# A change to a kernel

A Trainium2 kernel in Tile for eight cores. Each change is traced through the code before it is run; then its result is given, and at the end why.

## The inputs

From the reference program:

~~~python
kernel_name = 'mk_decoder_postln_d1_seqx_r4_c9a954'
~~~

The reference program's inputs, by name, type and shape, before any split over the cores:

~~~text
x: bfloat16 [32, 128, 512]
ctx_2048: bfloat16 [32, 128, 512]
L0_attn_in_proj_w: bfloat16 [2192, 512]
L0_attn_conv_w: bfloat16 [1152, 4]
L0_attn_conv_b: bfloat16 [1152]
L0_attn_dt_bias: bfloat16 [16]
L0_attn_A_log: bfloat16 [16]
L0_attn_D: bfloat16 [16]
L0_attn_norm_w: bfloat16 [1024]
L0_attn_out_proj_w: bfloat16 [512, 1024]
L0_xattn_Wq: bfloat16 [512, 512]
L0_xattn_bq: bfloat16 [512]
L0_xattn_Wk: bfloat16 [512, 512]
L0_xattn_bk: bfloat16 [512]
L0_xattn_Wv: bfloat16 [512, 512]
L0_xattn_bv: bfloat16 [512]
L0_xattn_Wo: bfloat16 [512, 512]
L0_xattn_bo: bfloat16 [512]
L0_ffn_w_gate: bfloat16 [2048, 512]
L0_ffn_w_up: bfloat16 [2048, 512]
L0_ffn_w_down: bfloat16 [512, 2048]
~~~

## The kernel

This version passes the check below.

~~~python
import numpy as np
import ml_dtypes
import concourse.bass as bass
import concourse.tile as tile
from concourse import mybir
F32 = mybir.dt.float32
BF = mybir.dt.bfloat16
F16 = mybir.dt.float16
ALU = mybir.AluOpType
ACT = mybir.ActivationFunctionType
AX = mybir.AxisListType
ALL = ("core_a", "core_b", "hbm")
RG = [list(range(8))]
MAGIC = 12582912.0
HMAGIC = 1536.0
BMAGIC = 192.0
BIG = -1.0e30
def input_shard_spec():
    return {
        "x": (ALL, None, None),
        "ctx_2048": (ALL, None, None),
        "L0_attn_out_proj_w": (ALL, None),
        "L0_xattn_Wq": (ALL, None),
        "L0_xattn_Wk": (ALL, None),
        "L0_xattn_Wv": (ALL, None),
        "L0_xattn_Wo": (ALL, None),
        "L0_ffn_w_gate": (ALL, None),
        "L0_ffn_w_up": (ALL, None),
        "L0_ffn_w_down": (ALL, None),
    }
def _consts():
    p = np.arange(128)
    t = p % 8
    tri = (p[:, None] > p[None, :]).astype(float)
    caus = (p[:, None] <= p[None, :]).astype(float)
    e0 = np.zeros((128, 128))
    e0[0] = 1
    oneh = np.zeros((128, 128))
    mrow = np.zeros((128, 128))
    sel = np.zeros((128, 16, 128))
    for j in range(4):
        for r in range(8):
            oneh[32 * j + r] = t == r
            mrow[32 * j + r] = np.where(t != r, BIG, 0.0)
            sel[32 * j + 16 + r] = (t == r)[None, :]
        for b in range(16):
            sel[32 * j + b, b, :] = 1
    mxc = np.zeros((128, 4, 16))
    for r in range(8):
        mxc[:, :, r] = np.where(t != r, BIG, 0.0)[:, None]
    parts = dict(tri=tri, caus=caus, e0=e0, oneh=oneh, mrow=mrow, mxc=mxc.reshape(128, 64), sel=sel.reshape(128, 2048))
    return parts
def merge(a, b, na, nb):
    pa = pb = 0
    la = lb = True
    while la or lb:
        if la and (not lb or pa * nb <= pb * na):
            try:
                next(a)
            except StopIteration:
                la = False
            pa += 1
        else:
            try:
                next(b)
            except StopIteration:
                lb = False
            pb += 1
def chain(*gens):
    for g in gens:
        yield from g
def kernel(tc, ins, outs):
    nc = tc.nc
    out = outs[0]
    X = {k.replace("L0_", ""): v[tuple(slice(None) for _ in v.shape)] for k, v in ins.items()}
    from contextlib import ExitStack
    with ExitStack() as es:
        cp = es.enter_context(tc.tile_pool(name="consts", bufs=1, side="left"))
        wp = es.enter_context(tc.tile_pool(name="weights", bufs=1, side="left"))
        sp = es.enter_context(tc.tile_pool(name="small", bufs=4, side="left"))
        esL, esR = ExitStack(), ExitStack()
        lp = esL.enter_context(tc.tile_pool(name="early1", bufs=1, side="left"))
        ap = es.enter_context(tc.tile_pool(name="acts", bufs=1, side="right"))
        mp = esR.enter_context(tc.tile_pool(name="early2", bufs=1, side="right"))
        ppA = es.enter_context(tc.tile_pool(name="psA", bufs=2, space=bass.MemoryType.PSUM))
        ppB = es.enter_context(tc.tile_pool(name="psB", bufs=2, space=bass.MemoryType.PSUM))
        def psA(dt=F32):
            return ppA.tile([128, 2, 512 if dt == F32 else 1024], dt, tag="psA", name="psA")
        def psB(dt=F32):
            return ppB.tile([128, 2, 512 if dt == F32 else 1024], dt, tag="psB", name="psB")
        ident = cp.tile([128, 128], BF, name="ident")
        idc = nc.inline_tensor(np.eye(128).astype(ml_dtypes.bfloat16), name="c_ident")
        nc.scalar.dma_start(out=ident[:], in_=idc[:, :])
        xs = mp.tile([128, 4, 512], BF, name="xs")
        nc.sync.dma_start(out=xs[:], in_=X["x"].rearrange("b p d -> p b d"))
        W = X["attn_in_proj_w"]
        wb = lp.tile([128, 512], BF, name="wb")
        nc.scalar.dma_start(out=wb[:], in_=W[2048:2176, :])
        wdt = lp.tile([16, 512], BF, name="wdt")
        nc.scalar.dma_start(out=wdt[:], in_=W[2176:2192, :])
        wst = {}
        def load_w(g):
            w_ = lp.tile([128, 4, 512], BF, name="wst", bufs=2)
            nc.sync.dma_start(out=w_[:], in_=W[g * 512 : g * 512 + 512, :].rearrange("(m p) d -> p m d", p=128))
            wst[g] = w_
        load_w(2)
        load_w(3)
        cs = _consts()
        names = list(cs)
        allc = np.concatenate([cs[n] for n in names], axis=1).astype(ml_dtypes.bfloat16)
        ch = nc.inline_tensor(allc, name="c_all")
        ctile = cp.tile([128, allc.shape[1]], BF, name="ctile")
        convw = lp.tile([128, 9, 4], BF, name="convw")
        nc.scalar.dma_start(out=convw[:], in_=X["attn_conv_w"].rearrange("(m p) k -> p m k", p=128))
        K, o = {}, 0
        for n in names:
            K[n] = ctile[:, o : o + cs[n].shape[1]]
            o += cs[n].shape[1]
        def bcast(name, n):
            t_ = cp.tile([128, n], BF, name=name)
            nc.gpsimd.dma_start(out=t_[:], in_=X[name].unsqueeze(0).to_broadcast([128, n]))
            return t_
        dtb = bcast("attn_dt_bias", 16)
        alog = bcast("attn_A_log", 16)
        Dv = bcast("attn_D", 16)
        convb = lp.tile([128, 1024], BF, name="convb")
        nc.vector.memset(convb[:], 0.0)
        nc.scalar.dma_start(out=convb[0:1, :], in_=X["attn_conv_b"][0:1024].unsqueeze(0))
        cbbc = cp.tile([64, 2], BF, name="cbbc")
        nc.scalar.dma_start(out=cbbc[:], in_=X["attn_conv_b"][1024:1152].rearrange("(a p) -> p a", p=64))
        wout_n = lp.tile([64, 1024], BF, name="wout_n")
        nc.sync.dma_start(out=wout_n[:], in_=X["attn_out_proj_w"][:, :])
        nw = cp.tile([128, 8], BF, name="nw")
        nc.sync.dma_start(out=nw[:], in_=X["attn_norm_w"].rearrange("(m p) -> p m", p=128))
        wqkv_n = lp.tile([64, 3, 512], BF, name="wqkv_n")
        for i, n in enumerate(["Wq", "Wk", "Wv"]):
            nc.sync.dma_start(out=wqkv_n[:, i, :], in_=X["xattn_" + n][:, :])
        wo_n = lp.tile([64, 512], BF, name="wo_n")
        nc.sync.dma_start(out=wo_n[:], in_=X["xattn_Wo"][:, :])
        nc.scalar.dma_start(out=ctile[:], in_=ch[:, :])
        wf_n = lp.tile([128, 3, 1024], BF, name="wf_n")
        nc.sync.dma_start(out=wf_n[:, 0, :].rearrange("p (a d) -> p a d", a=2), in_=X["ffn_w_gate"].rearrange("(a p) d -> p a d", p=128))
        nc.sync.dma_start(out=wf_n[:, 1, :].rearrange("p (a d) -> p a d", a=2), in_=X["ffn_w_up"].rearrange("(a p) d -> p a d", p=128))
        for hf in range(2):
            nc.sync.dma_start(out=wf_n[64 * hf : 64 * hf + 64, 2, :], in_=X["ffn_w_down"][:, 1024 * hf : 1024 * hf + 1024])
        bqkv = cp.tile([16, 2, 32], BF, name="bqkv")
        bvb = cp.tile([128, 32], BF, name="bvb")
        bor = cp.tile([128, 512], BF, name="bor")
        nc.gpsimd.memset(bor[:], 0.0)
        def late_loads():
            load_w(0)
            nc.sync.dma_start(out=bvb[:], in_=X["xattn_bv"].rearrange("(h d) -> h d", h=16).unsqueeze(1).to_broadcast([16, 8, 32]))
            for i, n in enumerate(["bq", "bk"]):
                nc.sync.dma_start(out=bqkv[:, i, :], in_=X["xattn_" + n].rearrange("(h d) -> h d", h=16))
            nc.sync.dma_start(out=bor[0:1, :], in_=X["xattn_bo"].unsqueeze(0))
            load_w(1)
            cxs = lp.tile([128, 4, 512], BF, name="wst", bufs=2)
            nc.sync.dma_start(out=cxs[:], in_=X["ctx_2048"].rearrange("b p d -> p b d"))
            return cxs
        ones = cp.tile([128, 128], BF, name="ones")
        nc.vector.memset(ones[:], 1.0)
        onesf = cp.tile([128, 128], F32, name="onesf")
        nc.vector.memset(onesf[:], 1.0)
        mhalf = cp.tile([128, 4], F32, name="mhalf")
        nc.vector.memset(mhalf[:], -0.5)
        hpB = lp.tile([128, 4, 131], BF, name="hpB")
        nc.vector.memset(hpB[:, :, 0:3], 0.0)
        hpt = [lp.tile([128, 2, 4, 131], BF, name=f"hp{i}") for i in range(2)]
        for t_ in hpt:
            nc.vector.memset(t_[:, :, :, 0:3], 0.0)
        Dg = lp.tile([128, 9, 4, 128], BF, name="Dg")
        for ms in ((8, 9), (0, 4), (4, 8)):
            n = (ms[1] - ms[0]) * 4
            nc.gpsimd.affine_select(out=Dg[:, ms[0] : ms[1], :, :].rearrange("p m k c -> p (m k) c"), in_=convw[:, ms[0] : ms[1], :].rearrange("p m k -> p (m k)").unsqueeze(2).to_broadcast([128, n, 128]),
                                    pattern=[[0, n], [1, 128]], compare_op=ALU.is_equal, fill=0.0, base=0, channel_multiplier=-1)
        def transpose_act(src, dst, j, eng, ps):
            t_ = ps(BF)
            for c in range(4):
                nc.tensor.transpose(t_[:, 0, c * 128 : c * 128 + 128], src[:, c * 128 : c * 128 + 128], ident[:])
            o_ = dst[:, :, j * 128 : j * 128 + 128]
            i_ = t_[:, 0, :512].rearrange("p (c t) -> p c t", c=4)
            if eng == "a":
                nc.scalar.copy(o_, i_)
            else:
                nc.vector.tensor_copy(o_, i_)
        xT = lp.tile([128, 4, 512], BF, name="xT")
        for j in range(4):
            transpose_act(xs[:, j, :], xT, j, "av"[j % 2], psA)
        WINb = lp.tile([128, 4, 128], BF, name="WINb")
        WDT = lp.tile([128, 4, 16], BF, name="WDT")
        t_ = psB(BF)
        for c in range(4):
            nc.tensor.transpose(t_[:, 0, c * 128 : c * 128 + 128], wb[:, c * 128 : c * 128 + 128], ident[:])
        for c in range(4):
            nc.tensor.transpose(t_[:, 1, c * 16 : c * 16 + 16], wdt[:, c * 128 : c * 128 + 128], ident[:16, :16])
        nc.vector.tensor_copy(WDT[:].rearrange("p c o -> p (c o)"), t_[:, 1, :64])
        nc.scalar.copy(WINb[:].rearrange("p c o -> p (c o)"), t_[:, 0, :512])
        def win_pair(g, i, ps):
            w_ = wst[g]
            wt = lp.tile([128, 2, 4, 128], BF, name="wint", bufs=2)
            t_ = ps(BF)
            for mi in range(2):
                for c in range(4):
                    nc.tensor.transpose(t_[:, 0, mi * 512 + c * 128 : mi * 512 + c * 128 + 128], w_[:, 2 * i + mi, c * 128 : c * 128 + 128], ident[:])
            nc.scalar.copy(wt[:].rearrange("p m c o -> p (m c o)"), t_[:, 0, :])
            return wt
        def proj(w_, bank):
            for c in range(4):
                nc.tensor.matmul(bank, w_[:, c, :], xT[:, c, :], start=(c == 0), stop=(c == 3))
        Aneg = cp.tile([128, 16], F32, name="Aneg")
        nc.scalar.activation(Aneg[:], alog[:], ACT.Exp)
        nc.vector.tensor_scalar(Aneg[:], Aneg[:], -1.0, None, op0=ALU.mult)
        t_ = psA()
        for j in range(4):
            for c in range(4):
                nc.tensor.matmul(t_[:, 0, j * 16 : j * 16 + 16], xT[:, c, j * 128 : j * 128 + 128], WDT[:, c, :], start=(c == 0), stop=(c == 3))
        proj(WINb, t_[:, 1, :])
        dtt = cp.tile([128, 4, 16], F32, name="dtt")
        nc.vector.tensor_tensor(dtt[:], t_[:, 0, :64].rearrange("p (a b) -> p a b", a=4), dtb[:].unsqueeze(1).to_broadcast([128, 4, 16]), op=ALU.add)
        nc.vector.tensor_copy(hpB[:, :, 3:], t_[:, 1, :].rearrange("p (b l) -> p b l", b=4))
        za = cp.tile([128, 4, 16], F32, name="za")
        nc.scalar.activation(za[:], dtt[:], ACT.Abs)
        nc.scalar.activation(za[:], za[:], ACT.Exp, scale=-1.0)
        nc.scalar.activation(za[:], za[:], ACT.Ln, bias=1.0)
        nc.vector.tensor_scalar(dtt[:], dtt[:], 0.0, None, op0=ALU.max)
        nc.vector.tensor_tensor(dtt[:], dtt[:], za[:], op=ALU.add)
        Adt = cp.tile([128, 4, 16], F32, name="Adt")
        nc.vector.tensor_tensor(Adt[:], dtt[:], Aneg[:].unsqueeze(1).to_broadcast([128, 4, 16]), op=ALU.mult)
        hs = mp.tile([128, 4, 1024], BF, name="hs")
        def h_proj(q):
            wt = win_pair(2 + q // 2, q % 2, psB)
            t_ = psA()
            for i in range(2):
                proj(wt[:, i, :, :], t_[:, i, :])
            nc.vector.tensor_copy(hpt[q % 2][:, :, :, 3:], t_[:].rearrange("p m (b l) -> p m b l", b=4))
        def h_conv(q):
            hp = hpt[q % 2]
            t_ = psB()
            for i in range(2):
                m = 2 * q + i
                for b in range(4):
                    o_ = t_[:, i, b * 128 : b * 128 + 128]
                    for k in range(4):
                        nc.tensor.matmul(o_, hp[:, i, b, k : k + 128], Dg[:, m, k, :], start=(k == 0), stop=False)
                    nc.tensor.matmul(o_, K["e0"], convb[:, m * 128 : m * 128 + 128], start=False, stop=True)
            nc.scalar.activation(hs[:, :, q * 256 : q * 256 + 256].rearrange("p b (i c) -> p i b c", i=2), t_[:].rearrange("p i (b c) -> p i b c", b=4), ACT.Silu)
        BC = mp.tile([64, 2, 512], BF, name="BC")
        cbf = cp.tile([64, 2], F32, name="cbf")
        def bc_conv():
            t_ = psA()
            for i in range(2):
                for k in range(4):
                    nc.tensor.matmul(t_[:64, i, :], Dg[:, 8, k, i * 64 : i * 64 + 64], hpB[:, :, k : k + 128], start=(k == 0), stop=(k == 3))
            nc.vector.tensor_copy(cbf[:], cbbc[:])
            for i in range(2):
                nc.scalar.activation(BC[:, i, :], t_[:64, i, :], ACT.Silu, bias=cbf[:, i : i + 1])
        h_proj(0)
        h_proj(1)
        bc_conv()
        h_conv(0)
        cxs = late_loads()
        woutT = lp.tile([128, 8, 64], BF, name="woutT")
        wqkvT = lp.tile([128, 3, 4, 64], BF, name="wqkvT")
        woT = lp.tile([128, 4, 64], BF, name="woT")
        t_ = psA(BF)
        for m in range(8):
            nc.tensor.transpose(t_[:, 0, m * 64 : m * 64 + 64], wout_n[:, m * 128 : m * 128 + 128], ident[:64, :64])
        nc.vector.scalar_tensor_tensor(woutT[:], t_[:, 0, :512].rearrange("p (m o) -> p m o", m=8), 0.5, nw[:].unsqueeze(2).to_broadcast([128, 8, 64]), op0=ALU.mult, op1=ALU.mult)
        for i in range(3):
            for c in range(4):
                o = (i * 4 + c) * 64
                nc.tensor.transpose(t_[:, 1, o : o + 64], wqkv_n[:, i, c * 128 : c * 128 + 128], ident[:64, :64])
        nc.vector.tensor_copy(wqkvT[:].rearrange("p i c o -> p (i c o)"), t_[:, 1, :768])
        h_proj(2)
        h_conv(1)
        t_ = psA(BF)
        for m in range(4):
            nc.tensor.transpose(t_[:, 0, m * 64 : m * 64 + 64], wo_n[:, m * 128 : m * 128 + 128], ident[:64, :64])
        nc.vector.tensor_copy(woT[:].rearrange("p m o -> p (m o)"), t_[:, 0, :256])
        h_proj(3)
        h_conv(2)
        part = cp.tile([128, 4], F32, name="part")
        nc.vector.memset(part[:], 0.0)
        t_ = psA()
        for i in range(3):
            nc.scalar.activation(t_[:].rearrange("p a f -> p (a f)"), wf_n[:, i, :], ACT.Abs, accum_out=part[:, i : i + 1])
        h_conv(3)
        t_ = psA()
        nc.tensor.matmul(t_[:, 0, :4], onesf[:], part[:], start=True, stop=True)
        psum_s = cp.tile([128, 16], F32, name="psum_s")
        nc.vector.memset(psum_s[:], 0.0)
        nc.vector.tensor_copy(psum_s[:, :4], t_[:, 0, :4])
        WOUT = wp.tile([128, 8, 8, 64], BF, name="WOUT")
        WQKV = wp.tile([128, 8, 3, 4, 64], BF, name="WQKV")
        WO = wp.tile([128, 8, 4, 64], BF, name="WO")
        PSUMS = cp.tile([128, 8, 16], F32, name="PSUMS")
        DI = mp.tile([128, 16, 128], BF, name="DI")
        jobs = [(WQKV, wqkvT, "R p i c o -> S p R i c o"), (PSUMS, psum_s, "R p f -> S p R f"), (WOUT, woutT, "R p m o -> S p R m o"), (WO, woT, "R p m o -> S p R m o")]
        with tc.collective(replica_groups=RG, shared_outs=[j[0][:] for j in jobs], sems=4) as cc:
            incs = [cc.remote_dma_broadcast_einops(d[:], s_[:], remote_sem=cc.sems[i], repeat=pat) for i, (d, s_, pat) in enumerate(jobs)]
            nc.gpsimd.affine_select(out=DI[:], in_=Dv[:].unsqueeze(2).to_broadcast([128, 16, 128]), pattern=[[0, 16], [1, 128]], compare_op=ALU.is_equal, fill=0.0, base=0, channel_multiplier=-1)
            hd_, M_, YF, SQ = {}, {}, {}, {}
            def make_aT(b, i):
                aT = mp.tile([128, 8, 128], BF, name="aT", bufs=2)
                nc.gpsimd.affine_select(out=aT[:], in_=Adt[:, b, i * 8 : i * 8 + 8].unsqueeze(2).to_broadcast([128, 8, 128]), pattern=[[0, 8], [1, 128]], compare_op=ALU.is_ge, fill=0.0, base=0, channel_multiplier=-1)
                return aT
            def stage1(b):
                aT0 = make_aT(b, 0)
                aT1 = make_aT(b, 1)
                hd = mp.tile([128, 16, 64], BF, name="hd", bufs=2)
                nc.gpsimd.tensor_tensor(hd[:], hs[:, b, :].rearrange("p (h q) -> p h q", h=16), dtt[:, b, :].unsqueeze(2).to_broadcast([128, 16, 64]), op=ALU.mult)
                hd_[b] = hd
                t_ = psA()
                nc.tensor.matmul(t_[:, 0, :128], BC[:, 0, b * 128 : b * 128 + 128], BC[:, 1, b * 128 : b * 128 + 128], start=True, stop=True)
                Gm = mp.tile([128, 128], BF, name="Gm", bufs=2)
                nc.vector.tensor_tensor(Gm[:], t_[:, 0, :128], K["caus"], op=ALU.mult)
                yield
                M_[b] = []
                for aT in (aT0, aT1):
                    t_ = psA()
                    for q in range(2):
                        nc.tensor.matmul(t_[:, q, :], K["tri"], aT[:, q * 4 : q * 4 + 4, :].rearrange("p h l -> p (h l)"), start=True, stop=True)
                    E = mp.tile([128, 8, 128], BF, name="E", bufs=4)
                    nc.scalar.activation(E[:].rearrange("p h l -> p (h l)"), t_[:].rearrange("p a f -> p (a f)"), ACT.Exp)
                    nc.vector.tensor_tensor(E[:], E[:], Gm[:].unsqueeze(1).to_broadcast([128, 8, 128]), op=ALU.mult)
                    M_[b].append(E)
                    yield
            def stage2(b, ps):
                yf = mp.tile([128, 8, 128], BF, name="yf", bufs=2)
                sq = mp.tile([128, 8, 128], BF, name="sq", bufs=1)
                YF[b], SQ[b] = yf, sq
                t_ = ps()
                for m in range(8):
                    for i in range(2):
                        h = 2 * m + i
                        o = t_[64 * i : 64 * i + 64, m // 4, (m % 4) * 128 : (m % 4) * 128 + 128]
                        nc.tensor.matmul(o, hd_[b][:, h, :], M_[b][h // 8][:, h % 8, :], start=True, stop=False)
                    for i in range(2):
                        h = 2 * m + i
                        o = t_[64 * i : 64 * i + 64, m // 4, (m % 4) * 128 : (m % 4) * 128 + 128]
                        nc.tensor.matmul(o, hs[:, b, h * 64 : h * 64 + 64], DI[:, h, :], start=False, stop=True)
                    if m % 4 == 3:
                        yield
                nc.vector.tensor_tensor(yf[:], t_[:].rearrange("p a (m l) -> p (a m) l", m=4), gs[:, :, b * 128 : b * 128 + 128], op=ALU.mult)
                nc.scalar.activation(sq[:], yf[:], ACT.Square)
                yield
            def layernorm(r, o):
                st = sp.tile([128, 6], F32, name="st")
                nc.vector.bn_stats(st[:], r)
                mv = sp.tile([128, 2], F32, name="mv")
                nc.vector.bn_aggr(mv[:], st[:])
                rs = sp.tile([128, 1], F32, name="rs")
                nc.vector.tensor_scalar(rs[:], mv[:, 1:2], 1e-5, None, op0=ALU.add)
                nc.gpsimd.tensor_tensor(rs[:], rs[:], mhalf[:, 0:1], op=ALU.pow)
                nc.vector.tensor_scalar(o, r, mv[:, 0:1], rs[:], op0=ALU.subtract, op1=ALU.mult)
            x1 = ap.tile([128, 4, 512], BF, name="x1")
            x1T = ap.tile([128, 4, 512], BF, name="x1T")
            def stage3(j, ps):
                t_ = ps()
                for m in range(8):
                    nc.tensor.matmul(t_[:, 1, :], YF[j][:, m, :], WOUT[:, :, m, :], start=(m == 0), stop=(m == 7))
                for m in range(8):
                    nc.tensor.matmul(t_[:, 0, 0:1], SQ[j][:, m, :], ones[:, 0:1], start=(m == 0), stop=(m == 7))
                rsy = sp.tile([128, 1], F32, name="rsy")
                nc.vector.tensor_scalar(rsy[:], t_[:, 0, 0:1], 0.25 / 1024, 1e-6, op0=ALU.mult, op1=ALU.add)
                nc.gpsimd.tensor_tensor(rsy[:], rsy[:], mhalf[:, 0:1], op=ALU.pow)
                yield
                r = sp.tile([128, 512], F32, name="r", bufs=2)
                nc.vector.scalar_tensor_tensor(r[:], t_[:, 1, :], rsy[:], xs[:, j, :], op0=ALU.mult, op1=ALU.add)
                layernorm(r[:], x1[:, j, :])
                yield
                transpose_act(x1[:, j, :], x1T, j, "a", ps)
                yield
            gs = mp.tile([128, 8, 512], BF, name="gs")
            cT = mp.tile([128, 4, 512], BF, name="cT")
            def gates():
                for g in range(2):
                    for i in range(2):
                        wt = win_pair(g, i, psB)
                        yield
                        t_ = psB()
                        for k in range(2):
                            proj(wt[:, k, :, :], t_[:, k, :])
                        m = g * 4 + i * 2
                        th = mp.tile([128, 1024], BF, name="gth", bufs=1)
                        nc.scalar.activation(th[:], t_[:].rearrange("p a f -> p (a f)"), ACT.Tanh, scale=0.5)
                        nc.vector.scalar_tensor_tensor(gs[:, m : m + 2, :].rearrange("p a f -> p (a f)"), th[:], 1.0, t_[:].rearrange("p a f -> p (a f)"), op0=ALU.add, op1=ALU.mult)
                        yield
                for j in range(4):
                    transpose_act(cxs[:, j, :], cT, j, "a", psB)
                    yield
            merge(chain(stage1(0), stage1(1)), gates(), 6, 12)
            for i, (d, s_, pat) in enumerate(jobs):
                cc.wait_inc(cc.sems[i], incs[i], acquire=[d[:]])
        bqkvT = cp.tile([128, 2, 16], F32, name="bqkvT")
        KX = ap.tile([128, 16, 16, 8], BF, name="KX")
        QX = ap.tile([128, 16, 16, 8], BF, name="QX")
        VX = mp.tile([128, 16, 16, 8], BF, name="VX")
        VB = ap.tile([128, 4, 16, 33], BF, name="VB")
        nc.gpsimd.memset(VB[:], 1.0)
        def blkv(t_, j, blk):
            return t_[32 * j : 32 * j + 32, blk, :, :].rearrange("p h t -> p (h t)")
        def qkv(i, srcT, dst, js, ps):
            p0, p1 = 32 * js[0], 32 * js[-1] + 32
            for h8 in range(2):
                t_ = ps()
                for hh in range(8):
                    h = h8 * 8 + hh
                    for c in range(4):
                        for j in js:
                            nc.tensor.matmul(t_[32 * j : 32 * j + 32, hh // 4, (hh % 4) * 128 : (hh % 4) * 128 + 128],
                                             WQKV[:, h // 2, i, c, (h % 2) * 32 : (h % 2) * 32 + 32],
                                             srcT[:, c, j * 128 : j * 128 + 128], start=(c == 0), stop=(c == 3))
                    if hh % 4 == 3:
                        yield
                    if i == 0 and hh % 4 == 3:
                        for h in range(h8 * 8 + hh - 3, h8 * 8 + hh + 1):
                            nc.scalar.activation(dst[p0:p1, :, h, :], t_[p0:p1, hh // 4, (h % 4) * 128 : (h % 4) * 128 + 128].rearrange("p (b t) -> p b t", b=16), ACT.Identity, bias=bqkvT[p0:p1, i, h : h + 1])
                o_ = dst[p0:p1, :, h8 * 8 : h8 * 8 + 8, :].rearrange("p b h t -> p h b t")
                i_ = t_[p0:p1].rearrange("p a (h b t) -> p (a h) b t", h=4, b=16)
                if i == 1:
                    nc.vector.tensor_tensor(o_, i_, bqkvT[p0:p1, i, h8 * 8 : h8 * 8 + 8].unsqueeze(2).unsqueeze(3).to_broadcast([p1 - p0, 8, 16, 8]), op=ALU.add)
                elif i == 2:
                    nc.scalar.copy(o_, i_)
        def kproj():
            t_ = psB(BF)
            bqkv4 = cp.tile([16, 2, 4, 32], BF, name="bqkv4")
            nc.vector.tensor_copy(bqkv4[:], bqkv[:].unsqueeze(2).to_broadcast([16, 2, 4, 32]))
            for i in range(2):
                nc.tensor.transpose(t_[:, 0, i * 16 : i * 16 + 16], bqkv4[:, i, :, :].rearrange("h r d -> h (r d)"), ident[:16, :16])
            nc.vector.tensor_copy(bqkvT[:], t_[:, 0, :32].rearrange("p (a b) -> p a b", a=2))
            yield
            yield from qkv(1, cT, KX, range(4), psB)
        def vproj():
            yield from qkv(2, cT, VX, range(4), psB)
            yield
            for j2 in range(2):
                t_ = psB(BF)
                for blk in range(16):
                    for ji in range(2):
                        j = j2 * 2 + ji
                        nc.tensor.transpose(t_[:, ji, blk * 32 : blk * 32 + 32], blkv(VX, j, blk), ident[32 * j : 32 * j + 32, 32 * j : 32 * j + 32])
                nc.vector.tensor_tensor(VB[:, j2 * 2 : j2 * 2 + 2, :, 0:32], t_[:, :, :512].rearrange("p j (b d) -> p j b d", b=16), bvb[:].unsqueeze(1).unsqueeze(2).to_broadcast([128, 2, 16, 32]), op=ALU.add)
                yield
        def run(*gens):
            for _ in chain(*gens):
                pass
        def step(g, n=1):
            for _ in range(n):
                next(g, None)
        k_, v_, a0, a1 = kproj(), vproj(), stage3(0, psA), stage3(1, psA)
        run(stage2(0, psA), stage2(1, psA))
        step(k_, 3)
        step(a0)
        step(k_, 2)
        step(a1)
        run(k_)
        step(a0)
        step(v_, 2)
        step(a1)
        step(a0, 2)
        run(stage1(2))
        step(v_, 2)
        step(a1, 2)
        run(v_)
        run(stage1(3))
        wsc = cp.tile([128, 4], F32, name="wsc")
        nc.vector.tensor_reduce(wsc[:], PSUMS[:, :, :4].rearrange("p r f -> p f r"), axis=AX.X, op=ALU.add)
        nc.vector.tensor_scalar(wsc[:], wsc[:], 1.0 / (2048 * 512), 1e-5, op0=ALU.mult, op1=ALU.add)
        winv = cp.tile([128, 4], F32, name="winv")
        nc.vector.reciprocal(winv[:], wsc[:])
        wneg = cp.tile([128, 4], F32, name="wneg")
        nc.vector.tensor_scalar(wneg[:], wsc[:], -1.0, None, op0=ALU.mult)
        for i in range(3):
            f = wf_n[:, i, :]
            nc.vector.tensor_scalar(f, f, wneg[:, i : i + 1], wsc[:, i : i + 1], op0=ALU.max, op1=ALU.min)
            nc.vector.tensor_scalar(f, f, winv[:, i : i + 1], BMAGIC, op0=ALU.mult, op1=ALU.add)
            nc.vector.tensor_scalar(f, f, BMAGIC, None, op0=ALU.subtract)
        wgT = []
        for i in range(2):
            wT = mp.tile([128, 4, 256], BF, name=f"wT{i}")
            t_ = psB(BF)
            for c in range(4):
                for a in range(2):
                    o = (c * 2 + a) * 128
                    nc.tensor.transpose(t_[:, 0, o : o + 128], wf_n[:, i, a * 512 + c * 128 : a * 512 + c * 128 + 128], ident[:])
            nc.scalar.copy(wT[:].rearrange("p c o -> p (c o)"), t_[:, 0, :])
            wgT.append(wT)
        wdT = mp.tile([128, 16, 64], BF, name="wdT")
        t_ = psB(BF)
        for c in range(8):
            nc.tensor.transpose(t_[:, 0, c * 128 : c * 128 + 128], wf_n[:, 2, c * 128 : c * 128 + 128], ident[:])
        nc.vector.tensor_copy(wdT[:].rearrange("p (a c) o -> p c a o", a=2), t_[:, 0, :].rearrange("p (c a o) -> p c a o", c=8, a=2))
        esL.close()
        lw = es.enter_context(tc.tile_pool(name="ffnw", bufs=1, side="left", reuse_waits="tile"))
        WG = [lw.tile([128, 8, 4, 256], BF, name=f"WG{i}") for i in range(2)]
        WD = lw.tile([128, 8, 16, 64], BF, name="WD")
        jobs = [(WG[0], wgT[0], "R p c o -> S p R c o"), (WG[1], wgT[1], "R p c o -> S p R c o"), (WD, wdT, "R p c o -> S p R c o")]
        fcc = tc.collective(replica_groups=RG, shared_outs=[j[0][:] for j in jobs], sems=3)
        cc = fcc.__enter__()
        fincs = [(cc.sems[i], cc.remote_dma_broadcast_einops(d[:], s_[:], remote_sem=cc.sems[i], repeat=pat), d) for i, (d, s_, pat) in enumerate(jobs)]
        mx = ap.tile([128, 4, 32], BF, name="mx")
        nc.vector.tensor_copy(mx[:, :, 16:32], K["mxc"].rearrange("p (j r) -> p j r", j=4))
        aug = ap.tile([128, 128], BF, name="aug")
        A = ap.tile([128, 4, 4, 16, 8], BF, name="A")
        identh = ident[:].rearrange("p (m a t) -> p m a t", m=4, a=4)
        sel = K["sel"].rearrange("p (b t) -> p b t", b=16)
        def attn(j, ps):
            p0, p1 = 32 * j, 32 * j + 32
            for b8 in range(2):
                T = ps()
                for bi in range(8):
                    o = T[:, bi // 4, (bi % 4) * 128 : (bi % 4) * 128 + 128]
                    nc.tensor.matmul(o, K["oneh"][p0:p1, :], K["mrow"][p0:p1, :], start=True, stop=False)
                    nc.tensor.matmul(o, blkv(QX, j, b8 * 8 + bi), blkv(KX, j, b8 * 8 + bi), start=False, stop=True)
                with nc.allow_low_precision(reason="row max rounded to bf16"):
                    nc.vector.tensor_reduce(mx[:, j, b8 * 8 : b8 * 8 + 8], T[:].rearrange("p a (b g) -> p (a b) g", b=4), axis=AX.X, op=ALU.max, negate=True)
                yield
            t_ = ps(BF)
            nc.tensor.transpose(t_[p0:p1, 0, :128], mx[:, j, :], ident[:])
            nc.vector.tensor_copy(aug[p0:p1, :], t_[p0:p1, 0, :128])
            yield
            P = ap.tile([128, 16, 128], BF, name="P", bufs=2)
            for b8 in range(2):
                T = ps()
                for bi in range(8):
                    blk = b8 * 8 + bi
                    o = T[:, bi // 4, (bi % 4) * 128 : (bi % 4) * 128 + 128]
                    nc.tensor.matmul(o, sel[p0:p1, blk, :], aug[p0:p1, :], start=True, stop=False)
                    nc.tensor.matmul(o, blkv(KX, j, blk), blkv(QX, j, blk), start=False, stop=True)
                nc.scalar.activation(P[:, b8 * 8 : b8 * 8 + 8, :].rearrange("p b t -> p (b t)"), T[:].rearrange("p a f -> p (a f)"), ACT.Exp)
                yield
            t_ = ps()
            for blk in range(16):
                nc.tensor.matmul(t_[:, blk // 8, (blk % 8) * 33 : (blk % 8) * 33 + 33], P[:, blk, :], VB[:, j, blk, :], start=True, stop=True)
            tv = t_[:, :, : 8 * 33].rearrange("p a (b d) -> p a b d", b=8)
            rec = sp.tile([128, 2, 8], F32, name="rec")
            nc.vector.reciprocal(rec[:].unsqueeze(3), tv[:, :, :, 32:33])
            An = ap.tile([128, 2, 8, 32], BF, name="An", bufs=2)
            nc.vector.tensor_tensor(An[:], tv[:, :, :, 0:32], rec[:].unsqueeze(3).to_broadcast([128, 2, 8, 32]), op=ALU.mult)
            yield
            A_ = ps()
            for blk in range(16):
                for a in range(4):
                    nc.tensor.matmul(A_[32 * a : 32 * a + 32, 0, blk * 32 : blk * 32 + 32], An[:, blk // 8, blk % 8, :], identh[:, :, a, :], start=True, stop=True)
            nc.scalar.copy(A[:, j, :, :, :].rearrange("p m b t -> p b m t"), A_[:, 0, :].rearrange("p (b m t) -> p b m t", b=16, m=4))
            yield
        WO_T = {}
        def wo(j, ps):
            T = ps()
            WO_T[j] = T
            nc.tensor.matmul(T[:, 0, :], K["e0"], bor[:], start=True, stop=False)
            for c in range(4):
                nc.tensor.matmul(T[:, 0, c * 128 : c * 128 + 128], x1T[:, c, j * 128 : j * 128 + 128], ident[:], start=False, stop=False)
            for m in range(4):
                nc.tensor.matmul(T[:, 0, :], A[:, j, m, :, :].rearrange("p b t -> p (b t)"), WO[:, :, m, :], start=False, stop=(m == 3))
            yield
        x2 = ap.tile([128, 4, 512], F32, name="x2")
        x2T = ap.tile([128, 4, 512], BF, name="x2T")
        sx = cp.tile([128, 4], F32, name="sx")
        sg = cp.tile([128, 4], F32, name="sg")
        def ln2(j, ps):
            r = sp.tile([128, 512], F32, name="r", bufs=2)
            layernorm(WO_T[j][:, 0, :], x2[:, j, :])
            am = sp.tile([128, 1], F32, name="am")
            nc.vector.tensor_reduce(am[:], x2[:, j, :], axis=AX.X, op=ALU.max, apply_absolute_value=True)
            nc.vector.tensor_scalar(am[:], am[:], 1e-5, None, op0=ALU.max)
            inv = sp.tile([128, 1], F32, name="inv")
            nc.vector.reciprocal(inv[:], am[:])
            nc.vector.tensor_scalar(inv[:], inv[:], 127.0, None, op0=ALU.mult)
            nc.vector.tensor_scalar(sx[:, j : j + 1], am[:], 1.0 / 127.0, None, op0=ALU.mult)
            nc.vector.tensor_scalar(sg[:, j : j + 1], sx[:, j : j + 1], wsc[:, 0:1], 0.5, op0=ALU.mult, op1=ALU.mult)
            nc.scalar.activation(r[:], x2[:, j, :], ACT.Copy, scale=inv[:], bias=MAGIC)
            qb = sp.tile([128, 512], BF, name="qb", bufs=1)
            nc.vector.tensor_scalar(qb[:], r[:], MAGIC, 127.0, op0=ALU.subtract, op1=ALU.min)
            yield
            transpose_act(qb[:], x2T, j, "a", ps)
            yield
        merge(chain(qkv(0, x1T, QX, [0, 1], psA), attn(0, psA), wo(0, psA), ln2(0, psA), attn(1, psA), wo(1, psA), ln2(1, psA)), chain(stage2(2, psB), stage2(3, psB), stage3(2, psB), stage3(3, psB), qkv(0, x1T, QX, [2, 3], psB)), 24, 16)
        esR.close()
        lp = es.enter_context(tc.tile_pool(name="ffn", bufs=1, side="right", reuse_waits="tile"))
        for sm, inc, d in fincs:
            cc.wait_inc(sm, inc, acquire=[d[:]])
        fcc.__exit__(None, None, None)
        ident16 = cp.tile([128, 128], F16, name="ident16")
        nc.vector.tensor_copy(ident16[:], ident[:])
        ev = es.enter_context(tc.tile_pool(name="ev", bufs=1, side="left"))
        EV = [[(ev.tile([128, 8, 512], BF, name=f"EV{j}"), 0, 512)] for j in range(3)]
        EV.append([(ev.tile([128, 8, 256], BF, name=f"EV3{i}"), i * 256, i * 256 + 256) for i in range(2)])
        def SEM(cc, j, i):
            return cc.sems[j + i]
        st = {}
        alt = [0]
        def psX(dt=F32):
            alt[0] ^= 1
            return psA(dt) if alt[0] else psB(dt)
        def gate_up(j, ps):
            h = lp.tile([128, 2048], BF, name="h", bufs=1)
            am2 = sp.tile([128, 2], F32, name="am2")
            for f in range(2):
                g_ = ps()
                for i in range(2):
                    for c in range(4):
                        nc.tensor.matmul(g_[:, i, :], x2T[:, c, j * 128 : j * 128 + 128], WG[0][:, f * 4 + i * 2 : f * 4 + i * 2 + 2, c, :], start=(c == 0), stop=(c == 3))
                    yield
                th = lp.tile([128, 1024], F32, name="th", bufs=2)
                nc.scalar.activation(th[:], g_[:].rearrange("p a f -> p (a f)"), ACT.Tanh, scale=sg[:, j : j + 1])
                u_ = ps()
                for i in range(2):
                    for c in range(4):
                        nc.tensor.matmul(u_[:, i, :], x2T[:, c, j * 128 : j * 128 + 128], WG[1][:, f * 4 + i * 2 : f * 4 + i * 2 + 2, c, :], start=(c == 0), stop=(c == 3))
                    yield
                nc.vector.scalar_tensor_tensor(h[:, f * 1024 : f * 1024 + 1024], th[:], 1.0, u_[:].rearrange("p a f -> p (a f)"), op0=ALU.add, op1=ALU.mult)
                nc.vector.tensor_reduce(am2[:, f : f + 1], h[:, f * 1024 : f * 1024 + 1024], axis=AX.X, op=ALU.max, apply_absolute_value=True)
            am = sp.tile([128, 1], F32, name="am")
            nc.vector.tensor_tensor(am[:], am2[:, 0:1], am2[:, 1:2], op=ALU.max)
            su = sp.tile([128, 1], F32, name="su")
            nc.vector.tensor_scalar(su[:], sx[:, j : j + 1], wsc[:, 1:2], 0.5, op0=ALU.mult, op1=ALU.mult)
            nc.vector.tensor_scalar(am[:], am[:], su[:], 1e-5, op0=ALU.mult, op1=ALU.max)
            inv = sp.tile([128, 1], F32, name="inv")
            nc.vector.reciprocal(inv[:], am[:])
            nc.vector.tensor_scalar(inv[:], inv[:], 127.0, su[:], op0=ALU.mult, op1=ALU.mult)
            sd = sp.tile([128, 1], F32, name="sd")
            nc.vector.tensor_scalar(sd[:], am[:], wsc[:, 2:3], 1.0 / 127.0, op0=ALU.mult, op1=ALU.mult)
            hq = lp.tile([128, 2048], F16, name="hq", bufs=2)
            nc.vector.tensor_scalar(hq[:], h[:], inv[:], HMAGIC, op0=ALU.mult, op1=ALU.add)
            st[j] = (hq, sd)
        incs = {}
        def down(j, cc, ps):
            hq, sd = st[j]
            hT = lp.tile([128, 16, 128], BF, name="hT", bufs=1)
            for q in range(2):
                t_ = ps(F16)
                for c in range(8):
                    nc.tensor.transpose(t_[:, 0, c * 128 : c * 128 + 128], hq[:, (q * 8 + c) * 128 : (q * 8 + c + 1) * 128], ident16[:])
                if q == 0:
                    nc.scalar.activation(hT[:, 0:8, :].rearrange("p c t -> p (c t)"), t_[:, 0, :], ACT.Copy, bias=-HMAGIC)
                else:
                    nc.vector.tensor_scalar(hT[:, 8:16, :].rearrange("p c t -> p (c t)"), t_[:, 0, :], HMAGIC, 127.0, op0=ALU.subtract, op1=ALU.min)
                yield
            o_ = ps()
            for c in range(16):
                nc.tensor.matmul(o_[:, 0, :], hT[:, c, :], WD[:, :, c, :], start=(c == 0), stop=(c == 15))
                if c % 4 == 3:
                    yield
            r = sp.tile([128, 512], F32, name="r", bufs=2)
            nc.vector.scalar_tensor_tensor(r[:], o_[:, 0, :], sd[:], x2[:, j, :], op0=ALU.mult, op1=ALU.add)
            ob = lp.tile([128, 512], BF, name="ob", bufs=4)
            layernorm(r[:], ob[:])
            for i, (dst, f0, f1) in enumerate(EV[j]):
                incs[j, i] = cc.remote_dma_broadcast_einops(dst[:], ob[:, f0:f1], remote_sem=SEM(cc, j, i), repeat="R p f -> S p R f")
        with tc.collective(replica_groups=RG, shared_outs=[e[0][:] for es_ in EV for e in es_], sems=5) as cc:
            merge(chain(attn(2, psB), wo(2, psB), ln2(2, psB), attn(3, psB), wo(3, psB), ln2(3, psB)), chain(gate_up(0, psA), gate_up(1, psA), down(0, cc, psA), down(1, cc, psA)), 19, 28)
            run(gate_up(2, psX), gate_up(3, psX), down(2, cc, psX), down(3, cc, psX))
            for j in range(4):
                for i, (dst, f0, f1) in enumerate(EV[j]):
                    cc.wait_inc(SEM(cc, j, i), incs[j, i], acquire=[dst[:]])
                    nc.sync.dma_start(out=out.rearrange("(r b) p d -> b p r d", b=4)[j][:, :, f0:f1], in_=dst[:])
~~~

## The check

Each version is built for the chip and then run in the instruction-level simulator with its race detector on. The run must end, and the outputs must be finite and agree with the reference within bounds. A version can fail by a data race, a semaphore race, a deadlock, NaN or inf, wrong values, a read of memory that it has not written, or a refusal by the build. The simulator fills memory that was never written with NaN and refuses most reads of bytes that still belong to an earlier tile. Tile gives a tile its slot at its first write; tiles of one tag take their slots in the order in which the code first writes them, while other ready work may be reordered; a deadlock over slots is found when the kernel is built.

## Change 1, to the kernel above

~~~diff
--- before.py
+++ after.py
@@ -576,7 +576,7 @@
             yield
             transpose_act(qb[:], x2T, j, "a", ps)
             yield
-        merge(chain(qkv(0, x1T, QX, [0, 1], psA), attn(0, psA), wo(0, psA), ln2(0, psA), attn(1, psA), wo(1, psA), ln2(1, psA)), chain(stage2(2, psB), stage2(3, psB), stage3(2, psB), stage3(3, psB), qkv(0, x1T, QX, [2, 3], psB)), 24, 16)
+        merge(chain(qkv(0, x1T, QX, [0, 1], psA), attn(0, psA), wo(0, psA), ln2(0, psA)), chain(stage2(2, psB), stage2(3, psB), stage3(2, psB), stage3(3, psB)), 14, 12)
         esR.close()
         lp = es.enter_context(tc.tile_pool(name="ffn", bufs=1, side="right", reuse_waits="tile"))
         for sm, inc, d in fincs:
@@ -650,8 +650,13 @@
             for i, (dst, f0, f1) in enumerate(EV[j]):
                 incs[j, i] = cc.remote_dma_broadcast_einops(dst[:], ob[:, f0:f1], remote_sem=SEM(cc, j, i), repeat="R p f -> S p R f")
         with tc.collective(replica_groups=RG, shared_outs=[e[0][:] for es_ in EV for e in es_], sems=5) as cc:
-            merge(chain(attn(2, psB), wo(2, psB), ln2(2, psB), attn(3, psB), wo(3, psB), ln2(3, psB)), chain(gate_up(0, psA), gate_up(1, psA), down(0, cc, psA), down(1, cc, psA)), 19, 28)
-            run(gate_up(2, psX), gate_up(3, psX), down(2, cc, psX), down(3, cc, psX))
+            merge(
+                chain(attn(1, psB), wo(1, psB), ln2(1, psB), qkv(0, x1T, QX, [2, 3], psB), attn(2, psB), wo(2, psB), ln2(2, psB), attn(3, psB), wo(3, psB), ln2(3, psB)),
+                chain(gate_up(0, psA), gate_up(1, psA), down(0, cc, psA), gate_up(2, psA), down(1, cc, psA)),
+                34,
+                36,
+            )
+            run(gate_up(3, psX), down(2, cc, psX), down(3, cc, psX))
             for j in range(4):
                 for i, (dst, f0, f1) in enumerate(EV[j]):
                     cc.wait_inc(SEM(cc, j, i), incs[j, i], acquire=[dst[:]])
~~~

### Trace

1. The diff, hunk by hunk.
 - First merge: the first chain loses `attn(1)`, `wo(1)` and `ln2(1)`, the second loses `qkv(0, x1T, QX, [2, 3], psB)`, and the weights become 14, 12. Touched: QX, mx, aug, A, x2, x2T, sx, sg, and tags psA, psB, P, An.
 - Last merge: those four generators join the first chain, on psB. The second chain becomes `gate_up(0)`, `gate_up(1)`, `down(0)`, `gate_up(2)`, `down(1)` on psA, with weights 34, 36.
 - `run` keeps `gate_up(3)`, `down(2)` and `down(3)`. Touched: h, th, hq, hT, ob, EV sends, `cc.sems`.

2. First merge counts. `qkv` with i == 0 yields at hh = 3 and 7 for two h8 values, which is 4. `attn` yields 2+1+2+1+1 = 7, `wo` 1, `ln2` 2, for a total of 14. `stage2` yields 2+1 = 3 and `stage3` yields 3, so the other side totals 12. `qkv` on [0, 1] reads x1T columns 0:256, written by the earlier `stage3(0)` and `stage3(1)`. These places are in order.

3. Do the moved generators read anything that `esR.close()` gave up? `attn(1)` reads QX, KX, VB (pool ap), K and sel (cp). `wo(1)` reads x1T and A (ap), WO (wp), bor and ident (cp). The moved `qkv` reads WQKV (wp), x1T and bqkvT. None comes from mp. x1T columns 256:512 come from `stage3(2)` and `stage3(3)`, which the first merge exhausts. This suspicion closes.

4. Operands and QX partitions. `attn(1)` slices partitions 32:64 of QX, and `qkv` over [0, 1] wrote 0:64. `attn(2)` and `attn(3)` need 64:128, written by `qkv` over [2, 3] earlier in the same chain. The generators only swap psA for psB, of equal shape, so engines and operands stay legal.

5. Last merge: who writes x2T before each `gate_up` reads it? `gate_up(j)` reads `x2T[:, c, j * 128 : j * 128 + 128]`. The writer is `transpose_act(qb[:], x2T, j, "a", ps)`, after the first yield of `ln2(j)`. For j = 0 it ran in the first merge. For j = 1 it now lies in the opposite chain, so the interleaving decides.

6. Counts. Chain a: calls 1 to 7 are `attn(1)`, call 8 reaches the yield of `wo(1)`, call 9 runs `ln2(1)` to its first yield, and call 10 emits the transposes and the copy into x2T columns 128:256. Chain b: `gate_up` yields 4 per f, so 8. Call 9 finishes `gate_up(0)` and enters `gate_up(1)`, emitting its first matmuls on x2T columns 128:256 before yielding.

7. The merge rule `pa * nb <= pb * na` is pa*36 <= pb*34. At 0, 0 a runs. At pa = 1, b runs twice (36 > 34). At pb = 2, a makes pa = 2, then b makes pb = 3, a makes pa = 3, and b makes pb = 4. At pb = 8 and pa = 7, 252 <= 272 runs a, so pa = 8. Then 288 > 272 and b takes its ninth call. Chain a has had 8 calls where 10 are needed. `gate_up(1)` therefore emits its matmuls before the copy into x2T[:, :, 128:256].

8. Can the scheduler repair that? Dependencies are taken from traced accesses in code order. The matmul read comes first, so the later copy becomes a write after a read and waits for the matmul. x2T is one tile of ap with its own bytes, and only `transpose_act` for j = 0 has written it, in columns 0:128. Columns 128:256 hold no written data.

9. The same test for `gate_up(2)`: it is entered on b call 8+8+6+1 = 23. At pb = 22 the product is 748, so pa stops at 21. The x2T write of `ln2(2)` needs a call 10+4+10 = 24. It is early too. `gate_up(3)` is in `run`, after the merge, with all of `ln2(3)` emitted.

10. The rest. `down(0)` and `down(1)` follow their own `gate_up`. st[1] is set on leaving `gate_up(1)`. hq has bufs=2: `gate_up(2)` takes the slot of hq(0), whose transposes in `down(0)` are already issued. Sends use sems j+i, so sems 0 to 4 each serve one transfer as before. Totals 34 and 36 match the generators.

11. Weighing. The counts fix the order of emission on every schedule: the first matmul of `gate_up(1)` reads x2T columns that nothing has written. NaN in later values would be a consequence of that read. The forecast is a read of unwritten memory, met first in `gate_up(1)`.

Verdict before the run: it reads memory that it has not written, or goes out of bounds (chance of passing: 3 in 100).

### Result

The version read memory that it had not written, or went out of bounds.

~~~text
concourse.bass_interp.WorkerFailure: Worker process crashed during simulation: 1 (exit code 1), 2 (exit code 1), 3 (exit code 1), 4 (exit code 1), 5 (exit code 1), 6 (exit code 1), 7 (exit code 1), 8 (exit code 1)
Worker 1 raised RuntimeError: Attempt to read data for sbuf tensor x2T_1610 (id: 130) accessed memory that's uninitialized
(The other workers' errors are in this exception's `raised`, and on stderr.)
~~~

## Trying a fix

Steps 6, 7 and 9 found this fault. The message's `x2T_1610` is the `x2T` whose columns 128:256 `gate_up(1)` reads on b call 9, before a call 10 writes them. The weights 34, 36 must change, which also cures `gate_up(2)`.

~~~diff
--- before.py
+++ after.py
@@ -655,5 +655,5 @@
                 chain(gate_up(0, psA), gate_up(1, psA), down(0, cc, psA), gate_up(2, psA), down(1, cc, psA)),
                 34,
-                36,
+                30,
             )
             run(gate_up(3, psX), down(2, cc, psX), down(3, cc, psX))
~~~

With 34, 30, at pb = 8 the product 9*30 = 270 <= 272 still runs a, so call 10 precedes b call 9. At pb = 22, 24*30 = 720 <= 748 brings pa to 25, past the needed 24. `gate_up(3)` follows the merge. The remaining risk is slots: psA and psB stay one per chain, and shared small tiles live within one call, while `hq` keeps its order. A fault hidden behind the crash is possible but unlikely. Chance of passing: 89 in 100.

The patched version passed the check.

The run confirms that the new weights cure the read; it timed nothing and did not use a chip. "The weights 34, 36 must change" is too strong: other orders of generators would serve. The margins are thin: exactly ten calls at pb = 8, and 25 where 24 are needed. The even spread is given up: the first chain is exhausted at pb = 30, so `down(1)` is emitted unpaired. The run did not test either margin alone.

## Why change 1 failed

`merge` fixes the order in which the code emits reads and writes, and Tile takes dependencies from that order: a read emitted before its producer does not wait for it. Before the change, the first merge exhausted `ln2(1)`, and `gate_up(2)` stood in the `run` after the last merge.

A chip would be harmed too (not run): by the code, the matmuls take whatever bytes SBUF holds there, and token groups 1 and 2 get wrong FFN values.

The trace in hindsight. The forecast was right, and steps 6 and 7 decided it. Step 8 turned the call counts into a read with no writer.

One clause of step 4 is inexact: only `attn(1)`, `wo(1)` and `ln2(1)` swap psA for psB, while `qkv` over [2, 3] was on psB already and `gate_up(2)` goes from psX to psA. Nothing in the forecast turns on it.

The second early read, found by step 9 in `gate_up(2)`, was never reached in the failing run. The patched version does not have it, since 23·30 = 690 <= 748 lets the first chain make its call 24 before the second makes its call 23. Step 10's account of hq slots and of one send per semaphore agrees with the code. No step rested on left-out lines.

To carry over. When a change puts a producer and its consumer in opposite chains of one merge, whichever of the two is moved, count calls to the producer's write and to the consumer's first read, and run the merge rule at that point. Weights that match the totals do not order the two.
